# Stage 2 row maxima: PE transposes through PSUM replaced by 32×32 Vector-engine transposes in SBUF, with filler matmuls in the drain of the max pipeline

A Trainium2 kernel in raw Bass, reviewed for correctness before it was run.

## The reference

~~~python
import numpy as np
import jax
import jax.numpy as jnp
def _softmax(x, axis=-1):
    return jax.nn.softmax(x, axis=axis)
def _gelu(x):
    return jax.nn.gelu(x, approximate=True)
def _silu(x):
    return jax.nn.silu(x)
def _sigmoid(x):
    return jax.nn.sigmoid(x)
def _layernorm(x, axis=-1, eps=1e-05):
    m = jnp.mean(x, axis=axis, keepdims=True)
    v = jnp.var(x, axis=axis, keepdims=True)
    return (x - m) / jnp.sqrt(v + eps)
def _scatter_add(tgt, idx, src, axis=0):
    return tgt.at[idx].add(src)
def _segment_sum(src, seg, n):
    return jax.ops.segment_sum(src, seg, n)
kernel_name = 'mk_seq_preln_d1_jaxref_r4_a0181b'
def setup_inputs(seed: int=0):
    np.random.seed(seed)
    _w = jnp.asarray
    def _L0_attn_setup():
        import jax, jax.numpy as jnp
        import numpy as np
        import math
        D_MODEL = 256
        NUM_HEADS = 16
        D_K = D_MODEL // NUM_HEADS
        THETA = 10000.0
        MAX_SEQ_LEN = 512
        B, S = (2, 512)
        def _trunc_normal(key, shape, std):
            x = jax.random.normal(key, shape, dtype=jnp.float32) * std
            return jnp.clip(x, -3.0 * std, 3.0 * std)
        def _rope(x):
            seq_len, d_k = (x.shape[-2], x.shape[-1])
            freqs = 1.0 / THETA ** (jnp.arange(0, d_k, 2, dtype=jnp.float32) / d_k)
            angles = jnp.arange(seq_len, dtype=jnp.float32)[:, None] * freqs[None, :]
            cos, sin = (jnp.cos(angles), jnp.sin(angles))
            x_even, x_odd = (x[..., 0::2], x[..., 1::2])
            x_even_rot = x_even * cos - x_odd * sin
            x_odd_rot = x_even * sin + x_odd * cos
            out = jnp.stack([x_even_rot, x_odd_rot], axis=-1)
            return out.reshape(x.shape)
        key = jax.random.key(seed)
        kx, kq, kk, kv, ko = jax.random.split(key, 5)
        std = math.sqrt(2.0 / (D_MODEL + D_MODEL))
        return {'x': jax.random.normal(kx, (B, S, D_MODEL), dtype=jnp.float32), 'Wq': _trunc_normal(kq, (D_MODEL, D_MODEL), std), 'Wk': _trunc_normal(kk, (D_MODEL, D_MODEL), std), 'Wv': _trunc_normal(kv, (D_MODEL, D_MODEL), std), 'Wo': _trunc_normal(ko, (D_MODEL, D_MODEL), std)}
    _L0_attn_in = _L0_attn_setup()
    def _L0_ffn_setup():
        import jax, jax.numpy as jnp
        import numpy as np
        B, S, D = (4, 512, 256)
        N_EXPERTS, EXPERT_SIZE = (16, 64)
        WIDTH = N_EXPERTS * EXPERT_SIZE
        key = jax.random.key(seed)
        k_x, k_w1, k_w2, k_g = jax.random.split(key, 4)
        x = jax.random.normal(k_x, (B, S, D), dtype=jnp.float32)
        w1 = jax.random.normal(k_w1, (D, WIDTH), dtype=jnp.float32) / np.sqrt(D).astype(np.float32)
        b1 = jnp.zeros((WIDTH,), dtype=jnp.float32)
        w2 = jax.random.normal(k_w2, (WIDTH, D), dtype=jnp.float32) / np.sqrt(WIDTH).astype(np.float32)
        b2 = jnp.zeros((D,), dtype=jnp.float32)
        return {'x': x, 'w1': w1, 'b1': b1, 'w2': w2, 'b2': b2}
    _L0_ffn_in = _L0_ffn_setup()
    _d = {'L0_attn_x': _L0_attn_in['x'], 'L0_attn_Wq': _L0_attn_in['Wq'], 'L0_attn_Wk': _L0_attn_in['Wk'], 'L0_attn_Wv': _L0_attn_in['Wv'], 'L0_attn_Wo': _L0_attn_in['Wo'], 'L0_ffn_w1': _L0_ffn_in['w1'], 'L0_ffn_b1': _L0_ffn_in['b1'], 'L0_ffn_w2': _L0_ffn_in['w2'], 'L0_ffn_b2': _L0_ffn_in['b2']}
    _x0 = _d['L0_attn_x']
    _d['L0_attn_x'] = jax.random.normal(jax.random.fold_in(jax.random.key(seed), 1), (4, 2048, 256), dtype=_x0.dtype)
    del _x0
    return _d
def reference(L0_attn_x, L0_attn_Wq, L0_attn_Wk, L0_attn_Wv, L0_attn_Wo, L0_ffn_w1, L0_ffn_b1, L0_ffn_w2, L0_ffn_b2):
    def _L0_attn_ref(x, Wq, Wk, Wv, Wo):
        import jax, jax.numpy as jnp
        import numpy as np
        import math
        D_MODEL = 256
        NUM_HEADS = 16
        D_K = D_MODEL // NUM_HEADS
        THETA = 10000.0
        MAX_SEQ_LEN = 512
        B, S = (2, 512)
        def _trunc_normal(key, shape, std):
            x = jax.random.normal(key, shape, dtype=jnp.float32) * std
            return jnp.clip(x, -3.0 * std, 3.0 * std)
        def _rope(x):
            seq_len, d_k = (x.shape[-2], x.shape[-1])
            freqs = 1.0 / THETA ** (jnp.arange(0, d_k, 2, dtype=jnp.float32) / d_k)
            angles = jnp.arange(seq_len, dtype=jnp.float32)[:, None] * freqs[None, :]
            cos, sin = (jnp.cos(angles), jnp.sin(angles))
            x_even, x_odd = (x[..., 0::2], x[..., 1::2])
            x_even_rot = x_even * cos - x_odd * sin
            x_odd_rot = x_even * sin + x_odd * cos
            out = jnp.stack([x_even_rot, x_odd_rot], axis=-1)
            return out.reshape(x.shape)
        b, s, d = x.shape
        Q = jnp.einsum('bsd,ed->bse', x, Wq).reshape(b, s, NUM_HEADS, D_K).transpose(0, 2, 1, 3)
        K = jnp.einsum('bsd,ed->bse', x, Wk).reshape(b, s, NUM_HEADS, D_K).transpose(0, 2, 1, 3)
        V = jnp.einsum('bsd,ed->bse', x, Wv).reshape(b, s, NUM_HEADS, D_K).transpose(0, 2, 1, 3)
        Q = _rope(Q)
        K = _rope(K)
        scores = jnp.einsum('bhqd,bhkd->bhqk', Q, K) / math.sqrt(D_K)
        causal_mask = jnp.triu(jnp.ones((s, s), dtype=bool), k=1)
        scores = jnp.where(causal_mask[None, None], -jnp.inf, scores)
        attn = jax.nn.softmax(scores, axis=-1)
        out = jnp.einsum('bhqk,bhkd->bhqd', attn, V)
        out = out.transpose(0, 2, 1, 3).reshape(b, s, d)
        return jnp.einsum('bsd,ed->bse', out, Wo)
    def _L0_ffn_ref(x, w1, b1, w2, b2):
        import jax, jax.numpy as jnp
        import numpy as np
        B, S, D = (4, 512, 256)
        N_EXPERTS, EXPERT_SIZE = (16, 64)
        WIDTH = N_EXPERTS * EXPERT_SIZE
        h = jax.nn.relu(jnp.einsum('bsd,dw->bsw', x, w1) + b1)
        return jnp.einsum('bsw,wd->bsd', h, w2) + b2
    x = L0_attn_x
    x = x + _L0_attn_ref(_layernorm(x, axis=-1), L0_attn_Wq, L0_attn_Wk, L0_attn_Wv, L0_attn_Wo)
    x = x + _L0_ffn_ref(_layernorm(x, axis=-1), L0_ffn_w1, L0_ffn_b1, L0_ffn_w2, L0_ffn_b2)
    return x
_drawn_inputs = setup_inputs
def setup_inputs(seed=0):
    import zlib
    import numpy as np
    out = dict(_drawn_inputs(seed))
    spreads = {'L0_ffn_b1': (0.0, 0.1), 'L0_ffn_b2': (0.0, 0.1)}
    factors = {}
    for name, (base, spread) in spreads.items():
        noise = np.random.default_rng([zlib.crc32(name.encode()), seed]).standard_normal(out[name].shape)
        drawn = base * np.exp(spread * noise) if base else spread * noise
        out[name] = jnp.asarray(drawn.astype(out[name].dtype))
    for name, factor in factors.items():
        out[name] = (out[name] * factor).astype(out[name].dtype)
    return out
~~~

## The kernel before

This version passed the check below.

Parts that the change does not touch are left out, as marked.

~~~python
from contextlib import ExitStack
import numpy as np
import concourse.bass as bass
from concourse import mybir
ALU = mybir.AluOpType
ACT = mybir.ActivationFunctionType
AX = mybir.AxisListType
F32 = mybir.dt.float32
F16 = mybir.dt.float16
P = 128
B, S, D, H, F = 4, 2048, 256, 16, 1024
DK = D // H
CH = 512
NC = S // CH
TPC = CH // P
NCHUNK = B * NC
KD = D // P
KF = F // P
G = 4
NG = H // G
GC = G * DK
NIT = B * NG
EPS = 1e-5
SX = 64.0
SH = 16.0
SQK = SX * SX
ROLE_ROWS = 3 * DK
MAXROW = ROLE_ROWS
HROWS = 64
NP = G // 2
STEPS = [(c, kb) for c in range(NC) for kb in range(TPC * (c + 1))]
NS = len(STEPS)
CHUNK_END = [max(s for s in range(NS) if STEPS[s][0] == c) for c in range(NC)]
CHUNK_START = [min(s for s in range(NS) if STEPS[s][0] == c) for c in range(NC)]
UNITS = G * NS
NDIAG = NC * TPC
SUMS = G * S // P
MASKED = -1e30
LAG = NS // 2
def is_diagonal(s):
    c, kb = STEPS[s]
    return kb >= TPC * c
# ... lines 43 to 50 left out
MAX_TILES = max_tiles()
MAX_END = [max(m for m in range(NS) if MAX_TILES[m][0] // TPC == c) + 1 for c in range(NC)]
def terms(a_hi, a_lo, b_hi, b_lo):
    return ((a_hi, b_hi), (a_hi, b_lo), (a_lo, b_hi))
def load_m(sp, ops, qk_d, i, p):
    for j in range(G):
        rows = slice(HROWS * (j % 2), HROWS * (j % 2) + DK)
        for qk, dst in ((0, ops.mq[rows, p, j // 2]), (1, ops.mk[rows, p, j // 2])):
            src = qk_d[bass.ds(i, 1), 0, qk, DK * j:DK * (j + 1), :].rearrange("a r t -> (a r) t")
            sp.dma_start(dst, src).then_inc(ops.m_in[p], 16)
def load_a(sp, ops, qk_d, i, p):
    for qk, roles in ((0, (0, 1, 0)), (1, (0, 0, 1))):
        for r, hl in enumerate(roles):
            for jj in range(2):
                rows = slice(HROWS * jj + DK * r, HROWS * jj + DK * (r + 1))
                dst = (ops.ak if qk else ops.aq)[rows, p]
                src = qk_d[bass.ds(i, 1), hl, qk].rearrange("a (jp jj r) t -> (a jj) r jp t", jj=2, r=DK)
                sp.dma_start(dst, src[jj]).then_inc(ops.a_in[p], 16)
def load_x(sp, ops, x, n, p):
    sp.dma_start(ops.xin[:, p], x[bass.ds(n * CH, CH), :].rearrange("(t p) d -> p t d", p=P)).then_inc(ops.x_in[p], 16)
# ... lines 71 to 75 left out
def load_att(sp, ops, att_d, rinv_d, b, cc, p):
    for g in range(NG):
# ... lines 78 to 81 left out
        for dst, src in ((ops.o_in, out), (ops.r_in, rinv)):
            sp.dma_start(dst[rows, p, g // 2, :], src).then_inc(ops.att_in[p], 16)
def scale_outputs(nc, pool, ops, n, p, use):
    pool.wait_ge(ops.att_in[p], 16 * 2 * NG * (use + 1))
    nc.gpsimd.tensor_tensor(ops.o_in[:, p], ops.o_in[:, p], ops.r_in[:, p], ALU.mult).then_inc(ops.scaled, 1)
def hi_outputs(nc, act, ops, n, p):
    act.wait_ge(ops.scaled, n + 1)
# ... lines 89 to 92 left out
class Operands:
    def __init__(self, nc, ctx):
        self.mq = ctx.enter_context(nc.sbuf_tensor("mq", [P, 2, NP, S], F16))
        self.mk = ctx.enter_context(nc.sbuf_tensor("mk", [P, 2, NP, S], F16))
        self.aq = ctx.enter_context(nc.sbuf_tensor("aq", [P, 2, NP, S], F16))
        self.ak = ctx.enter_context(nc.sbuf_tensor("ak", [P, 2, NP, S], F16))
        self.ident = ctx.enter_context(nc.sbuf_tensor("ident_sb", [P, P], F32))
        self.mask = ctx.enter_context(nc.sbuf_tensor("mask_sb", [P, CH], F32))
        self.const_in = ctx.enter_context(nc.semaphore("const_in"))
        self.xin = ctx.enter_context(nc.sbuf_tensor("xin3", [P, 2, TPC, D], F32))
        self.att_hi = ctx.enter_context(nc.sbuf_tensor("att_hi", [P, 2, KD, CH], F16))
        self.att_lo = ctx.enter_context(nc.sbuf_tensor("att_lo", [P, 2, KD, CH], F16))
        self.o_in = ctx.enter_context(nc.sbuf_tensor("o_in", [P, 2, KD, CH], F32))
        self.r_in = ctx.enter_context(nc.sbuf_tensor("r_in", [P, 2, KD, CH], F32))
        self.scaled = ctx.enter_context(nc.semaphore("att_scaled"))
        self.att_hi_done = ctx.enter_context(nc.semaphore("att_hi_done"))
        self.att_lo_done = ctx.enter_context(nc.semaphore("att_lo_done"))
        self.x_in = [ctx.enter_context(nc.semaphore(f"x_in{p}")) for p in range(2)]
        self.att_in = [ctx.enter_context(nc.semaphore(f"att_in{p}")) for p in range(2)]
        self.m_in = [ctx.enter_context(nc.semaphore(f"m_in{p}")) for p in range(2)]
        self.a_in = [ctx.enter_context(nc.semaphore(f"a_in{p}")) for p in range(2)]
def stage1(nc, x, w_qkv, cos_d, sin_d, ident_d, mask_d, qk_d, v_d, ops):
    with ExitStack() as ctx:
        def sb(name, shape, dt):
            return ctx.enter_context(nc.sbuf_tensor(name, shape, dt))
        def sem(name):
            return ctx.enter_context(nc.semaphore(name))
        NW = 3 * D
# ... lines 121 to 140 left out
        ps = ctx.enter_context(nc.psum_tensor("s1_ps", [P, 8, CH], F32))
        XT_BANK, QK_BANK, V_BANK = 0, 2, 6
# ... lines 143 to 157 left out
        MANY = NC + 1
# ... lines 159 to 167 left out
        def _(sp):
# ... lines 169 to 175 left out
            load_x(0, 0)
            sp.dma_start(ops.ident[:], ident_d).then_inc(ident_in, 16)
            sp.dma_start(w_f[:], w_qkv.rearrange("(k p) n -> p k n", p=P)).then_inc(w_in, 16)
            load_x(1, 1)
            for dst, src in ((cos, cos_d), (sin, sin_d)):
                sp.dma_start(dst[:], src).then_inc(trig_in, 16)
            sp.dma_start(ops.mask[:], mask_d).then_inc(ops.const_in, 16)
            for n in range(2):
                sp.wait_ge(xn_done, n + 1)
                load_x(n + 2, n)
            def step(n, cc, b, first, left):
                for g in range(NG):
                    sp.wait_ge(rlo_done, NG * (n + 1) + g + 1)
                    for hl, src in ((1, r_lo), (0, r_hi)):
                        dst = qk_d[bass.ds(NG * b + g, 1), hl, :, :, cc * CH:(cc + 1) * CH].rearrange(
                            "a q r t -> (a q r) t")
                        sp.dma_start(dst, src[:, g, :]).then_inc(qk_out[g], 16)
                    if g == 1 and left > 4:
                        sp.wait_ge(xn_done, n + 3)
                        load_x(n + 4, cc % 2)
                for pair in range(2):
                    sp.wait_ge(v_copied, 2 * (n + 1) + pair + 1)
                    dst = v_d[:, TPC * cc + 2 * pair:TPC * cc + 2 * pair + 2, bass.ds(NG * b, NG), :].rearrange(
                        "p t g n -> p t (g n)")
                    sp.dma_start(dst, vst[:, pair].rearrange("p t h e -> p t (h e)")).then_inc(v_out[pair], 16)
                if left == NC:
                    sp.wait_ge(ops_preset, 4)
# ... lines 203 to 213 left out
        def _(pe):
# ... lines 215 to 230 left out
            def project_v(n, p):
                for pair in range(2):
                    pe.wait_ge(v_copied, 2 * n + pair + 1)
                    for t in range(2):
                        mm = [(xt, w, k) for xt, w in terms(xt_hi, xt_lo, w_hi, w_lo) for k in range(KD)]
                        for q, (xt, w, k) in enumerate(mm):
                            tt = 2 * pair + t
                            last = nc.tensor.matmul(ps[:, V_BANK + pair, t * D:(t + 1) * D],
                                                    xt[:, p, k, tt * P:(tt + 1) * P], w[:, k, 2 * D:3 * D],
                                                    start=q == 0, stop=q == len(mm) - 1)
                    last.then_inc(v_ready, 1)
            def step(n, cc, b, first, left):
# ... lines 243 to 256 left out
        def _(dve):
# ... lines 258 to 261 left out
            def aggregate(n, p):
# ... lines 263 to 267 left out
                dve.wait_ge(mv_done, n + 1)
                nc.vector.tensor_scalar(negmean[:, p, :], mv[:, p, :, 0], -1.0, None, ALU.mult).then_inc(mean_done, 1)
            def invert_std(n, p):
                dve.wait_ge(std_done, n + 1)
                nc.vector.reciprocal(rstd[:, p, :], std[:, p, :]).then_inc(rstd_done, 1)
            def split_xt(n, p):
                dve.wait_ge(xhi_done, n + 1)
                for k in range(KD):
                    last = nc.vector.tensor_tensor(xt_lo[:, p, k], ps[:, XT_BANK + k], xt_hi[:, p, k], ALU.subtract)
                last.then_inc(xlo_done, 1)
            def rope(n, cc, g):
                tok = slice(cc * CH, (cc + 1) * CH)
                dve.wait_ge(qk_ready, NG * n + g + 1)
                dve.wait_ge(rlo_done, NG * n + g + 1)
                nc.vector.tensor_tensor(rot_a[:, g], ps[:, QK_BANK + g], cos[:, tok], ALU.mult)
                nc.vector.stream_shuffle(rot_b[:, g], ps[:, QK_BANK + g], [r ^ 1 for r in range(32)]
                                         ).then_inc(rot_read, 1)
            def split_rot(n, g):
# ... lines 286 to 309 left out
            for n in range(2):
                statistics(n, n, 0)
                aggregate(n, n)
                if n == 1:
                    nc.vector.memset(ops.ak[:].bitcast(F32), float(np.full(2, SQK, np.float16).view(np.float32)[0])
                                     ).then_inc(ops_preset, 1)
                invert_std(n, n)
            split_xt(0, 0)
            dve.wait_ge(whi_done, 1)
            nc.vector.scalar_tensor_tensor(w_lo[:].rearrange("p k n -> p (k n)"), w_f[:].rearrange("p k n -> p (k n)"),
                                           SX, w_hi[:].rearrange("p k n -> p (k n)"), ALU.mult, ALU.subtract
                                           ).then_inc(w_done, 1)
            dve.wait_ge(trig_in, 32)
# ... lines 323 to 326 left out
        def _(pool):
            nc.gpsimd.memset(vst[:], 1.0 / SX).then_inc(v_preset, 1)
            for buffer in (ops.mq, ops.mk, ops.aq):
                nc.gpsimd.memset(buffer[:].bitcast(F32), 0.0).then_inc(ops_preset, 1)
            pool.wait_ge(trig_in, 32)
            with pool.Fori(0, B) as b:
                for cc in range(NC):
                    for g in range(NG):
                        u = NG * (NC * b + cc) + g
                        tok = slice(cc * CH, (cc + 1) * CH)
                        pool.wait_ge(rot_read, u + 1 + NG)
                        nc.gpsimd.tensor_tensor(rot_b[:, g], rot_b[:, g], sin[:, tok], ALU.mult).then_inc(rotsin_done, 1)
                        pool.wait_ge(rotsin_done, u + 1)
                        nc.gpsimd.tensor_tensor(rot_a[:, g], rot_a[:, g], rot_b[:, g], ALU.add).then_inc(rot_done, 1)
        @block.scalar
        def _(act):
# ... lines 343 to 359 left out
            def hi_xt(n, p):
                act.wait_ge(xt_ready, n + 1)
                for k in range(KD):
                    last = nc.scalar.copy(xt_hi[:, p, k], ps[:, XT_BANK + k])
                last.then_inc(xhi_done, 1)
            def hi_rot(n, g):
# ... lines 366 to 368 left out
            def stage_v(n, pair):
                act.wait_ge(v_ready, 2 * n + pair + 1)
                act.wait_ge(v_out[pair], 16 * (n + 1))
                nc.scalar.activation(vst[:, pair, :, :, 0:DK],
                                     ps[:, V_BANK + pair].rearrange("p (t h e) -> p t h e", t=2, e=DK),
                                     ACT.Copy, scale=1.0 / SQK).then_inc(v_copied, 1)
            def step(n, cc, b, first, left):
                p = cc % 2
# ... lines 377 to 397 left out
                    act.wait_ge(w_in, 16)
                    nc.scalar.activation(w_hi[:], w_f[:], ACT.Copy, scale=SX).then_inc(whi_done, 1)
                    hi_xt(0, 0)
            act.wait_ge(v_preset, 1)
            steps(step, act)
            hi_rot(NCHUNK - 1, 2)
            stage_v(NCHUNK - 1, 0)
            hi_rot(NCHUNK - 1, 3)
            stage_v(NCHUNK - 1, 1)
def stage2(nc, x, qk_d, v_d, att_d, rinv_d, weight_ds, weights, ops):
    with ExitStack() as ctx:
        def sb(name, shape, dt):
            return ctx.enter_context(nc.sbuf_tensor(name, shape, dt))
        def sem(name):
            return ctx.enter_context(nc.semaphore(name))
        ident, mask = ops.ident, ops.mask
        mq, mk, aq, ak, m_in, a_in = ops.mq, ops.mk, ops.aq, ops.ak, ops.m_in, ops.a_in
        v = sb("s2_v", [P, 2, S // P, G, 2 * DK], F32)
        part = sb("s2_part", [P, NC, 2, NP, TPC, NC], F32)
        qmax = sb("s2_qmax", [P, NC, G * TPC], F32)
        nrow = sb("s2_nrow", [G * TPC, NC, P], F16)
        prob = sb("s2_prob", [P, 2, G, CH], F32)
        o_sb = sb("s2_o", [P, 2, CH], F32)
        sums = sb("s2_sums", [P, 2, SUMS], F32)
        rinv = sb("s2_rinv", [P, 2, SUMS], F32)
        w_f = [sb(f"s2_w{q}_f", hi.shape, F32) for q, (hi, lo) in enumerate(weights)]
        ps = ctx.enter_context(nc.psum_tensor("s2_ps", [P, 8, CH], F32))
        M_BANK, NM, S_BANK, SB, O_BANK = 0, 4, 4, 3, 7
        A_DMAS = 2 * 3 * 2
        part_preset = sem("s2_part_preset")
        v_in = [sem(f"s2_v_in{p}") for p in range(2)]
        m_ready, m_read = sem("s2_m_ready"), sem("s2_m_read")
        qmax_done = sem("s2_qmax_done")
        w_in, w_scaled, whi_done, w_done = sem("s2_w_in"), sem("s2_w_scaled"), sem("s2_whi_done"), sem("s2_w_done")
        masking, selecting = sem("s2_masking"), sem("s2_selecting")
        rows_in = [sem(f"s2_rows_in{c}") for c in range(NC)]
        s_ready, p_done, mask_done = sem("s2_s_ready"), sem("s2_p_done"), sem("s2_mask_done")
        pv_done, o_copied = sem("s2_pv_done"), sem("s2_o_copied")
        sums_in, rinv_done, rinv_out = sem("s2_sums_in"), sem("s2_rinv_done"), sem("s2_rinv_out")
        y_out = [sem(f"s2_y_out{p}") for p in range(2)]
        ROWS_TILES = 2
        ROWS_DMAS = G
        RINV_STEP = CHUNK_START[2] + 4
        LATE = NC - 1
        ST = G * NS
        STEPS_M = NIT * NS
        def rows_after(t):
            return [(t // NS, c) for c in range(NC) if t % NS == MAX_END[c]] if t % NS else \
                [(t // NS - 1, c) for c in range(NC) if t > 0 and MAX_END[c] == NS]
        rows_before = [0]
        for t in range(STEPS_M + 1):
            rows_before.append(rows_before[-1] + len(rows_after(t)))
        def m_use(t, j):
            return G * t + j + ROWS_TILES * rows_before[t]
        def rows_use(i, c):
            t = NS * i + MAX_END[c]
            return G * min(t + 1, STEPS_M) + ROWS_TILES * (rows_before[t] + rows_after(t).index((i, c)))
        def bank_of(use):
            return M_BANK + use % NM
        def s_bank(s, j):
            return S_BANK + (G * s + j) % SB
        def read_before(i, s, j):
            u = G * s + j
            last_in_bank = u - SB if u >= SB else max(t for t in range(ST) if t % SB == u) - ST
            return ST * i + last_in_bank + 1
        RANK = [sum(e < MAX_END[c] for e in MAX_END) for c in range(NC)]
        def crosses_diagonal(qt, kc):
            return kc == qt // TPC
        block = ctx.enter_context(nc.Block())
        @block.sync
        def _(sp):
            def load_v(i, p):
                sp.dma_start(v[:, p].rearrange("p k j e -> p k (j e)"),
                             v_d[:, :, bass.ds(i, 1), :].rearrange("p k a n -> p k (a n)")).then_inc(v_in[p], 16)
            def rows(i, c):
                sp.wait_ge(m_read, NM + rows_use(i, c) + ROWS_TILES)
                for j in range(G):
                    row = HROWS * (j % 2) + MAXROW
                    k = TPC * (NP * (j % 2) + j // 2)
                    sp.dma_start(aq[row:row + 1, i % 2, j // 2, c * CH:(c + 1) * CH], nrow[k:k + TPC, c, :]
                                 ).then_inc(rows_in[c], 16)
            def store(i, c):
                sp.wait_ge(o_copied, NC * i + c + 1)
                dst = att_d[bass.ds(i, 1), :, c * CH:(c + 1) * CH].rearrange("a p t -> (a p) t")
                sp.dma_start(dst, o_sb[:, c % 2]).then_inc(y_out[c % 2], 16)
            def load_sums(i):
                for q in range(2):
                    sp.wait_ge(y_out[q], 16 * (i + 1) * NC // 2)
                sp.dma_start(sums[:, i % 2], sums_of(att_d, i)).then_inc(sums_in, 16)
            def store_rinv(i):
                sp.wait_ge(rinv_done, i + 1)
                sp.dma_start(rows_of(rinv_d, i), rinv[:, i % 2]).then_inc(rinv_out, 16)
            def iteration(i, p, first=False, last=False, load2=True):
                if not first:
                    store(i - 1, NC - 1)
                rows(i, 1)
                if not last:
                    if not first:
                        sp.wait_ge(pv_done, NS * i + 2)
                    load_a(sp, ops, qk_d, i + 1, 1 - p)
                    load_v(i + 1, 1 - p)
                rows(i, 2)
                if not first:
                    load_sums(i - 1)
# ... lines 502 to 505 left out
                if load2:
                    sp.wait_ge(m_ready, m_use(NS * (i + 1) - 1, G - 1) + 1)
                    load_m(sp, ops, qk_d, i + 2, p)
                rows(i, 3)
                if last:
                    for q in range(2):
# ... lines 512 to 517 left out
                if not last:
                    rows(i + 1, 0)
            load_v(0, 0)
            for dst, src in zip(w_f, weight_ds):
                sp.dma_start(dst[:], src.rearrange("(k p) n -> p k n", p=P)).then_inc(w_in, 16)
            rows(0, 0)
            iteration(0, 0, first=True)
            for i in range(1, NIT - 3, 2):
                iteration(i, 1)
                iteration(i + 1, 0)
            iteration(NIT - 3, 1)
            iteration(NIT - 2, 0, load2=False)
            iteration(NIT - 1, 1, last=True, load2=False)
            store(NIT - 1, NC - 1)
            for p in range(2):
                sp.wait_ge(y_out[p], 16 * NIT * NC // 2)
            sp.wait_ge(rinv_out, 16 * (NIT - 1))
        @block.tensor
        def _(pe):
            def max_pair(t, pair):
                p, use = t // NS % 2, m_use(t, 2 * pair)
                if pair == 0 and t % NS == 0:
                    pe.wait_ge(m_in[p], 128 * (t // NS // 2 + 1))
                qt, kc = MAX_TILES[t % NS]
                w = min(CH, (qt + 1) * P - kc * CH)
                for jj in range(2):
                    rows = slice(HROWS * jj, HROWS * (jj + 1))
                    if crosses_diagonal(qt, kc):
                        pe.wait_ge(m_read, use + jj + 1)
                    elif jj == 0:
                        pe.wait_ge(m_read, use + 2)
                    nc.tensor.matmul(ps[:, bank_of(use + jj), 0:w], mq[rows, p, pair, qt * P:(qt + 1) * P],
                                     mk[rows, p, pair, kc * CH:kc * CH + w], start=True, stop=True).then_inc(m_ready, 1)
            def max_rows(i, c):
                use = rows_use(i, c)
                pe.wait_ge(qmax_done, NC * i + RANK[c] + 1)
                pe.wait_ge(m_read, use + ROWS_TILES)
                nc.tensor.transpose(ps[0:G * TPC, bank_of(use), 0:P], qmax[:, c, :], ident[:]
                                    ).then_inc(m_ready, ROWS_TILES)
            def score_tile(i, p, s, j):
                c, kb = STEPS[s]
                q0 = max(0, kb - TPC * c) * P
                pe.wait_ge(p_done, G + read_before(i, s, j))
                rows = slice(HROWS * (j % 2), HROWS * (j % 2 + 1))
                nc.tensor.matmul(ps[:, s_bank(s, j), q0:CH], ak[rows, p, j // 2, kb * P:(kb + 1) * P],
                                 aq[rows, p, j // 2, c * CH + q0:(c + 1) * CH], start=True, stop=True
                                 ).then_inc(s_ready, 1)
            def pv_step(i, p, s, part):
                c, kb = STEPS[s]
                q0 = max(0, kb - TPC * c) * P
                half = (CH - q0) // 2
                if part == 0:
                    if kb == 0:
                        pe.wait_ge(o_copied, NC * i + c)
                    if is_diagonal(s):
                        pe.wait_ge(mask_done, G * (NDIAG * i + diagonals(s) + 1))
                    else:
                        pe.wait_ge(p_done, ST * i + G * s + G + G)
                cols = slice(q0 + half * part, q0 + half * (part + 1))
                for j in range(G):
                    last = nc.tensor.matmul(ps[32 * j:32 * j + 32, O_BANK, cols], v[:, p, kb, j, :],
                                            prob[:, s % 2, j, cols], start=kb == 0 and part == 0,
                                            stop=kb == TPC * (c + 1) - 1 and part == 1)
                if part == 1:
                    last.then_inc(pv_done, 1)
            def value_step(i, p, s, part):
                if s > 0:
                    pv_step(i, p, s - 1, part)
                elif i > 0:
                    pv_step(i - 1, 1 - p, NS - 1, part)
            def iteration(i, p, use):
                pe.wait_ge(a_in[p], A_DMAS * 16 * (use + 1))
                pe.wait_ge(v_in[p], 16 * (use + 1))
                for s in range(NS):
                    t = NS * i + s + LAG
                    if s in CHUNK_START:
                        pe.wait_ge(rows_in[STEPS[s][0]], 16 * ROWS_DMAS * (i + 1))
                    score_tile(i, p, s, 0)
                    score_tile(i, p, s, 1)
                    if t < STEPS_M:
                        max_pair(t, 0)
                    score_tile(i, p, s, 2)
                    value_step(i, p, s, 0)
                    score_tile(i, p, s, 3)
                    if t < STEPS_M:
                        max_pair(t, 1)
                    value_step(i, p, s, 1)
                    if t <= STEPS_M:
                        for of, c in rows_after(t):
                            max_rows(of, c)
            for t in range(LAG):
                for pair in range(NP):
                    max_pair(t, pair)
                for of, c in rows_after(t):
                    max_rows(of, c)
            for u in range(NIT // 2):
                iteration(2 * u, 0, u)
                iteration(2 * u + 1, 1, u)
            pv_step(NIT - 1, 1, NS - 1, 0)
            pv_step(NIT - 1, 1, NS - 1, 1)
        @block.vector
        def _(dve):
            def max_of_pair(t, pair):
                qt, kc = MAX_TILES[t % NS]
                use = m_use(t, 2 * pair)
                w = min(CH, (qt + 1) * P - kc * CH)
                if not crosses_diagonal(qt, kc):
                    dve.wait_ge(m_ready, use + 2)
                    nc.vector.tensor_reduce(part[:, qt // TPC, :, pair, qt % TPC, kc],
                                            ps[:, bank_of(use):bank_of(use) + 2, 0:w], AX.X, ALU.max).then_inc(m_read, 2)
                    return
                for jj in range(2):
                    bank = bank_of(use + jj)
                    dve.wait_ge(m_ready, use + jj + 1)
                    dve.sem_inc(masking, 1)
                    nc.vector.tensor_tensor_reduce(
                        out=ps[:, bank, 0:w], in0=ps[:, bank, 0:w], in1=mask[:, CH - w:CH], scale=1.0,
                        scalar=MASKED, op0=ALU.add, op1=ALU.max,
                        accum_out=part[:, qt // TPC, jj, pair, qt % TPC, kc:kc + 1]).then_inc(m_read, 1)
            def max_of_chunk(i, c):
                dve.wait_ge(m_read, NM + m_use(NS * i + MAX_END[c] - 1, G - 1) + 1)
                nc.vector.tensor_reduce(qmax[:, c, :], part[:, c].rearrange("p j n q k -> p (j n q) k"), AX.X, ALU.max
                                        ).then_inc(qmax_done, 1)
            def rows_out(i, c):
                use = rows_use(i, c)
                dve.wait_ge(m_ready, use + ROWS_TILES)
                dve.wait_ge(rows_in[c], 16 * ROWS_DMAS * i)
                nc.vector.tensor_scalar(nrow[:, c, :], ps[0:G * TPC, bank_of(use), 0:P], -1.0 / SQK, None, ALU.mult
                                        ).then_inc(m_read, ROWS_TILES)
            def invert_sums(i):
                dve.wait_ge(sums_in, 16 * (i + 1))
                if i > 1:
                    dve.wait_ge(rinv_out, 16 * (i - 1))
                nc.vector.reciprocal(rinv[:, i % 2], sums[:, i % 2]).then_inc(rinv_done, 1)
            def step(t):
                if t < STEPS_M:
                    max_of_pair(t, 0)
                if t <= STEPS_M:
                    for of, c in rows_after(t):
                        max_of_chunk(of, c)
                if t < STEPS_M:
                    max_of_pair(t, 1)
                if t <= STEPS_M:
                    for of, c in rows_after(t):
                        rows_out(of, c)
            dve.sem_inc(m_read, NM)
            nc.vector.memset(part[:], -3e38).then_inc(part_preset, 1)
            dve.wait_ge(ops.const_in, 16)
            dve.wait_ge(part_preset, 1)
            for t in range(LAG):
                step(t)
            for i in range(NIT):
                for s in range(NS):
                    step(NS * i + s + LAG)
                    if s == RINV_STEP and i > 0:
                        invert_sums(i - 1)
        @block.scalar
        def _(act):
            def copy_o(i, c):
                act.wait_ge(pv_done, NS * i + CHUNK_END[c] + 1 + 2)
                act.wait_ge(y_out[c % 2], 16 * (2 * i + c // 2))
                nc.scalar.copy(o_sb[:, c % 2], ps[:, O_BANK]).then_inc(o_copied, 1)
            def iteration(i, first=False):
                for s in range(NS):
                    c, kb = STEPS[s]
                    q0 = max(0, kb - TPC * c) * P
                    act.wait_ge(pv_done, NS * i + s + 1)
                    for j in range(G):
                        act.wait_ge(s_ready, ST * i + G * s + j + 1)
                        nc.scalar.activation(prob[:, s % 2, j, q0:CH], ps[:, s_bank(s, j), q0:CH], ACT.Exp,
                                             scale=1.0 / (SQK * DK ** 0.5)).then_inc(p_done, 1)
                    if s == 0 and not first:
                        copy_o(i - 1, NC - 1)
# ... lines 691 to 693 left out
            act.sem_inc(p_done, G)
            iteration(0, first=True)
            for u in range(NIT // 2 - 1):
                iteration(2 * u + 1)
# ... lines 698 to 703 left out
        def _(pool):
# ... lines 705 to 714 left out
            def iteration(i, last=False):
                for s in range(NS):
                    if is_diagonal(s):
                        mask_step(i, s)
                    if last and s == CHUNK_START[LATE] + 4:
                        for n in range(2):
                            scale_outputs(nc, pool, ops, n, n, 0)
            pool.wait_ge(w_in, 16 * len(w_f))
            for q, (f, (hi, lo)) in enumerate(zip(w_f, weights)):
                flat = "p k n -> p (k n)"
                f, hi, lo = f[:].rearrange(flat), hi[:].rearrange(flat), lo[:].rearrange(flat)
                nc.gpsimd.tensor_scalar(f, f, SX, None, ALU.mult).then_inc(w_scaled, 1)
                pool.wait_ge(w_scaled, q + 1)
                nc.gpsimd.tensor_copy(hi, f).then_inc(whi_done, 1)
# ... lines 729 to 734 left out
def stage3(nc, x, att_d, rinv_d, weights, b1, b2, out, ops):
    with ExitStack() as ctx:
        def sb(name, shape, dt):
            return ctx.enter_context(nc.sbuf_tensor(name, shape, dt))
        def sem(name):
            return ctx.enter_context(nc.semaphore(name))
# ... lines 741 to 744 left out
        eps = sb("s3_eps", [P, 1], F32)
        ident, xin, att_hi, att_lo, x_in = ops.ident, ops.xin, ops.att_hi, ops.att_lo, ops.x_in
        last_sums = sb("s3_last_sums", [P, SUMS], F32)
        last_rinv = sb("s3_last_rinv", [P, SUMS], F32)
# ... lines 749 to 754 left out
        rstd = sb("s3_rstd", [P, 2, TPC], F32)
        xt_hi, xt_lo = sb("s3_xt_hi", [P, 2, KD, CH], F16), sb("s3_xt_lo", [P, 2, KD, CH], F16)
        h_f = sb("s3_h_f", [P, 2, CH], F32)
        h_hi, h_lo = sb("s3_h_hi", [P, 2, KF, CH], F16), sb("s3_h_lo", [P, 2, KF, CH], F16)
        y = sb("s3_y", [P, 2, TPC, D], F32)
        ps = ctx.enter_context(nc.psum_tensor("s3_ps", [P, 8, CH], F32))
        A_BANK, XT_BANK, H_BANK, Y_BANK = 0, 2, 4, 6
# ... lines 762 to 771 left out
        NPAIR = NCHUNK // 2
        block = ctx.enter_context(nc.Block())
        @block.sync
        def _(sp):
# ... lines 776 to 798 left out
            for cc in range(NC):
                step(B - 1, cc, True)
            for p in range(2):
                sp.wait_ge(y_out[p], 32 * (NPAIR + 1))
        @block.tensor
        def _(pe):
            def project(n, p):
                pe.wait_ge(ops.att_lo_done, n + 1)
                for pair in range(2):
                    pe.wait_ge(x2_done, 2 * n + pair + 1)
                    for t in range(2):
                        tt = 2 * pair + t
                        mm = [(a, w, k) for a, w in terms(att_hi, att_lo, wo_hi, wo_lo) for k in range(KD)]
                        for q, (a, w, k) in enumerate(mm):
                            last = nc.tensor.matmul(ps[:, A_BANK + pair, t * D:(t + 1) * D],
                                                    a[:, p, k, tt * P:(tt + 1) * P], w[:, k],
                                                    start=q == 0, stop=q == len(mm) - 1)
                    last.then_inc(a_ready, 1)
            def transposes(n, p):
                pe.wait_ge(xn_done, n + 1)
                pe.wait_ge(xlo_done, n)
                for k in range(KD):
                    for t in range(TPC):
                        last = nc.tensor.transpose(ps[:, XT_BANK + k, t * P:(t + 1) * P],
                                                   xn[:, p, t, k * P:(k + 1) * P], ident[:])
                last.then_inc(xt_ready, 1)
            def ffn1(n, p):
                pe.wait_ge(xlo_done, n + 1)
                for f in range(KF):
                    pe.wait_ge(h_done, KF * n + f + 1)
                    mm = [(w, a, k) for w, a in terms(w1_hi, w1_lo, xt_hi, xt_lo) for k in range(KD)]
                    for q, (w, a, k) in enumerate(mm):
                        last = nc.tensor.matmul(ps[:, H_BANK + f % 2], w[:, k, f * P:(f + 1) * P], a[:, p, k],
                                                start=q == 0, stop=q == len(mm) - 1)
                    last.then_inc(h_ready, 1)
            def ffn2_tile(n, p, tt):
# ... lines 835 to 838 left out
                for q, (a, w, k) in enumerate(mm):
                    last = nc.tensor.matmul(ps[:, Y_BANK + pair, t * D:(t + 1) * D],
                                            a[:, p, k, tt * P:(tt + 1) * P], w[:, k],
                                            start=q == 0, stop=q == len(mm) - 1)
# ... lines 843 to 861 left out
        def _(dve):
            def residual(n, p, use):
                dve.wait_ge(x_in[p], 16 * (use + 1))
                for pair in range(2):
                    dve.wait_ge(a_ready, 2 * n + pair + 1)
                    dve.wait_ge(x2b_done, n + 1)
                    nc.vector.scalar_tensor_tensor(x2[:, p, 2 * pair:2 * pair + 2].rearrange("p t d -> p (t d)"),
                                                   ps[:, A_BANK + pair], 1.0 / SQK,
                                                   xin[:, p, 2 * pair:2 * pair + 2].rearrange("p t d -> p (t d)"),
                                                   ALU.mult, ALU.add).then_inc(x2_done, 1)
            def statistics(n, p):
                dve.wait_ge(x2_done, 2 * (n + 1) + 2)
# ... lines 874 to 898 left out
            def output(n, p, use, pair):
# ... lines 900 to 902 left out
                nc.vector.scalar_tensor_tensor(y[:, p, 2 * pair:2 * pair + 2].rearrange("p t d -> p (t d)"),
                                               ps[:, Y_BANK + pair], 1.0 / (SH * SX),
                                               x2b[:, p, 2 * pair:2 * pair + 2].rearrange("p t d -> p (t d)"),
                                               ALU.mult, ALU.add).then_inc(y_done, 1)
            def step(n, p, use, next_use, last=False):
                for f in range(KF):
# ... lines 909 to 924 left out
            dve.wait_ge(w_in, 32)
            nc.vector.tensor_scalar(b1_s[:], b1_in[:], SH, None, ALU.mult).then_inc(preset, 1)
            residual(0, 0, 0)
            statistics(0, 0)
# ... lines 929 to 938 left out
        def _(act):
# ... lines 940 to 948 left out
            def relu(n, f):
                act.wait_ge(h_ready, KF * n + f + 1)
                act.wait_ge(hlo_done, KF * n + f + 1)
                nc.scalar.activation(h_f[:, f % 2], ps[:, H_BANK + f % 2], ACT.Relu, bias=b1_s[:, f:f + 1],
                                     scale=SH / SQK).then_inc(h_done, 1)
            def step(n, p, last=False, prepare=True):
                for f in range(KF):
                    relu(n, f)
# ... lines 957 to 995 left out
def layer(nc, x, wqkv, wo, w1, b1, w2, b2, cos_d, sin_d, ident_d, mask_d, out):
    qk_d = nc.dram_tensor("qk_scratch", (NIT, 2, 2, GC, S), F16, kind="Internal").ap()
    v_d = nc.dram_tensor("v_scratch", (P, S // P, NIT, G * 2 * DK), F32, kind="Internal").ap()
    att_d = nc.dram_tensor("att_scratch", (NIT, P, S), F32, kind="Internal").ap()
    rinv_d = nc.dram_tensor("rinv_scratch", (NIT, G, S), F32, kind="Internal").ap()
    with ExitStack() as ctx:
        weights = [[ctx.enter_context(nc.sbuf_tensor(f"{name}_{part}", [P, k, n], F16)) for part in ("hi", "lo")]
# ... lines 1003 to 1017 left out
def kernel(L0_attn_x, L0_attn_Wq, L0_attn_Wk, L0_attn_Wv, L0_attn_Wo, L0_ffn_w1, L0_ffn_b1, L0_ffn_w2, L0_ffn_b2):
# ... lines 1019 to 1034 left out
    args = [nc.dram_tensor(name, a.shape, mybir.dt.from_np(a.dtype), kind="ExternalInput").ap()
            for name, a in arrays.items()]
    out = nc.dram_tensor("out", (B * S, D), F32, kind="ExternalOutput").ap()
# ... lines 1038 to 1041 left out
~~~

## The change

The change takes the transposition of the per-query score maxima off the Tensor engine and out of the four M banks. Each chunk's maxima are padded to 32 columns, turned by the Vector engine in 32×32 blocks, scaled into `nrow` one step later, and sent to the `aq` bias rows by sixteen small DMAs instead of four. M-bank use numbering becomes a plain `G * t + j`. Once no max tiles are left, filler matmuls on diagonal steps keep the PE array busy.

~~~diff
--- before.py
+++ after.py
@@ -409,14 +409,16 @@
         def sb(name, shape, dt):
             return ctx.enter_context(nc.sbuf_tensor(name, shape, dt))
         def sem(name):
             return ctx.enter_context(nc.semaphore(name))
-        ident, mask = ops.ident, ops.mask
+        mask = ops.mask
+        TURN = 32
         mq, mk, aq, ak, m_in, a_in = ops.mq, ops.mk, ops.aq, ops.ak, ops.m_in, ops.a_in
         v = sb("s2_v", [P, 2, S // P, G, 2 * DK], F32)
         part = sb("s2_part", [P, NC, 2, NP, TPC, NC], F32)
-        qmax = sb("s2_qmax", [P, NC, G * TPC], F32)
-        nrow = sb("s2_nrow", [G * TPC, NC, P], F16)
+        qmax = sb("s2_qmax", [P, NC, TURN], F32)
+        qmax_t = sb("s2_qmax_t", [P, NC, TURN], F32)
+        nrow = sb("s2_nrow", [P, NC, TURN], F16)
         prob = sb("s2_prob", [P, 2, G, CH], F32)
         o_sb = sb("s2_o", [P, 2, CH], F32)
         sums = sb("s2_sums", [P, 2, SUMS], F32)
         rinv = sb("s2_rinv", [P, 2, SUMS], F32)
@@ -426,42 +428,35 @@
         A_DMAS = 2 * 3 * 2
         part_preset = sem("s2_part_preset")
         v_in = [sem(f"s2_v_in{p}") for p in range(2)]
         m_ready, m_read = sem("s2_m_ready"), sem("s2_m_read")
-        qmax_done = sem("s2_qmax_done")
+        qmax_preset, qmax_done, turned, nrow_done = sem("s2_qmax_preset"), sem("s2_qmax_done"), sem("s2_turned"), sem("s2_nrow_done")
         w_in, w_scaled, whi_done, w_done = sem("s2_w_in"), sem("s2_w_scaled"), sem("s2_whi_done"), sem("s2_w_done")
         masking, selecting = sem("s2_masking"), sem("s2_selecting")
         rows_in = [sem(f"s2_rows_in{c}") for c in range(NC)]
         s_ready, p_done, mask_done = sem("s2_s_ready"), sem("s2_p_done"), sem("s2_mask_done")
         pv_done, o_copied = sem("s2_pv_done"), sem("s2_o_copied")
         sums_in, rinv_done, rinv_out = sem("s2_sums_in"), sem("s2_rinv_done"), sem("s2_rinv_out")
         y_out = [sem(f"s2_y_out{p}") for p in range(2)]
-        ROWS_TILES = 2
-        ROWS_DMAS = G
+        ROWS_DMAS = G * P // TURN
         RINV_STEP = CHUNK_START[2] + 4
         LATE = NC - 1
         ST = G * NS
         STEPS_M = NIT * NS
-        def rows_after(t):
+        RANK = [sum(e < MAX_END[c] for e in MAX_END) for c in range(NC)]
+        def ended(t):
             return [(t // NS, c) for c in range(NC) if t % NS == MAX_END[c]] if t % NS else \
                 [(t // NS - 1, c) for c in range(NC) if t > 0 and MAX_END[c] == NS]
-        rows_before = [0]
-        for t in range(STEPS_M + 1):
-            rows_before.append(rows_before[-1] + len(rows_after(t)))
         def m_use(t, j):
-            return G * t + j + ROWS_TILES * rows_before[t]
-        def rows_use(i, c):
-            t = NS * i + MAX_END[c]
-            return G * min(t + 1, STEPS_M) + ROWS_TILES * (rows_before[t] + rows_after(t).index((i, c)))
+            return G * t + j
         def bank_of(use):
             return M_BANK + use % NM
         def s_bank(s, j):
             return S_BANK + (G * s + j) % SB
         def read_before(i, s, j):
             u = G * s + j
             last_in_bank = u - SB if u >= SB else max(t for t in range(ST) if t % SB == u) - ST
             return ST * i + last_in_bank + 1
-        RANK = [sum(e < MAX_END[c] for e in MAX_END) for c in range(NC)]
         def crosses_diagonal(qt, kc):
             return kc == qt // TPC
         block = ctx.enter_context(nc.Block())
         @block.sync
@@ -469,14 +464,16 @@
             def load_v(i, p):
                 sp.dma_start(v[:, p].rearrange("p k j e -> p k (j e)"),
                              v_d[:, :, bass.ds(i, 1), :].rearrange("p k a n -> p k (a n)")).then_inc(v_in[p], 16)
             def rows(i, c):
-                sp.wait_ge(m_read, NM + rows_use(i, c) + ROWS_TILES)
+                sp.wait_ge(nrow_done, NC * i + RANK[c] + 1)
                 for j in range(G):
                     row = HROWS * (j % 2) + MAXROW
                     k = TPC * (NP * (j % 2) + j // 2)
-                    sp.dma_start(aq[row:row + 1, i % 2, j // 2, c * CH:(c + 1) * CH], nrow[k:k + TPC, c, :]
-                                 ).then_inc(rows_in[c], 16)
+                    dst = aq[row:row + 1, i % 2, j // 2, c * CH:(c + 1) * CH].rearrange(
+                        "a (q u x) -> a u q x", u=P // TURN, x=TURN)
+                    for u in range(P // TURN):
+                        sp.dma_start(dst[:, u], nrow[TURN * u + k:TURN * u + k + TPC, c, :]).then_inc(rows_in[c], 16)
             def store(i, c):
                 sp.wait_ge(o_copied, NC * i + c + 1)
                 dst = att_d[bass.ds(i, 1), :, c * CH:(c + 1) * CH].rearrange("a p t -> (a p) t")
                 sp.dma_start(dst, o_sb[:, c % 2]).then_inc(y_out[c % 2], 16)
@@ -547,14 +544,14 @@
                     elif jj == 0:
                         pe.wait_ge(m_read, use + 2)
                     nc.tensor.matmul(ps[:, bank_of(use + jj), 0:w], mq[rows, p, pair, qt * P:(qt + 1) * P],
                                      mk[rows, p, pair, kc * CH:kc * CH + w], start=True, stop=True).then_inc(m_ready, 1)
-            def max_rows(i, c):
-                use = rows_use(i, c)
-                pe.wait_ge(qmax_done, NC * i + RANK[c] + 1)
-                pe.wait_ge(m_read, use + ROWS_TILES)
-                nc.tensor.transpose(ps[0:G * TPC, bank_of(use), 0:P], qmax[:, c, :], ident[:]
-                                    ).then_inc(m_ready, ROWS_TILES)
+            def filler_pair(p, s, pair):
+                qt, kc = MAX_TILES[(s + LAG) % NS]
+                for jj in range(2):
+                    rows = slice(HROWS * jj, HROWS * (jj + 1))
+                    nc.tensor.matmul(ps[:, M_BANK + 2 * pair + jj], mq[rows, p, pair, qt * P:(qt + 1) * P],
+                                     mk[rows, p, pair, 0:CH], start=True, stop=True)
             def score_tile(i, p, s, j):
                 c, kb = STEPS[s]
                 q0 = max(0, kb - TPC * c) * P
                 pe.wait_ge(p_done, G + read_before(i, s, j))
@@ -589,28 +586,29 @@
                 pe.wait_ge(a_in[p], A_DMAS * 16 * (use + 1))
                 pe.wait_ge(v_in[p], 16 * (use + 1))
                 for s in range(NS):
                     t = NS * i + s + LAG
+                    if t == STEPS_M:
+                        pe.wait_ge(m_read, NM + m_use(STEPS_M, 0))
                     if s in CHUNK_START:
                         pe.wait_ge(rows_in[STEPS[s][0]], 16 * ROWS_DMAS * (i + 1))
                     score_tile(i, p, s, 0)
                     score_tile(i, p, s, 1)
                     if t < STEPS_M:
                         max_pair(t, 0)
+                    elif is_diagonal(s):
+                        filler_pair(p, s, 0)
                     score_tile(i, p, s, 2)
                     value_step(i, p, s, 0)
                     score_tile(i, p, s, 3)
                     if t < STEPS_M:
                         max_pair(t, 1)
+                    elif is_diagonal(s):
+                        filler_pair(p, s, 1)
                     value_step(i, p, s, 1)
-                    if t <= STEPS_M:
-                        for of, c in rows_after(t):
-                            max_rows(of, c)
             for t in range(LAG):
                 for pair in range(NP):
                     max_pair(t, pair)
-                for of, c in rows_after(t):
-                    max_rows(of, c)
             for u in range(NIT // 2):
                 iteration(2 * u, 0, u)
                 iteration(2 * u + 1, 1, u)
             pv_step(NIT - 1, 1, NS - 1, 0)
@@ -634,37 +632,40 @@
                         out=ps[:, bank, 0:w], in0=ps[:, bank, 0:w], in1=mask[:, CH - w:CH], scale=1.0,
                         scalar=MASKED, op0=ALU.add, op1=ALU.max,
                         accum_out=part[:, qt // TPC, jj, pair, qt % TPC, kc:kc + 1]).then_inc(m_read, 1)
             def max_of_chunk(i, c):
-                dve.wait_ge(m_read, NM + m_use(NS * i + MAX_END[c] - 1, G - 1) + 1)
-                nc.vector.tensor_reduce(qmax[:, c, :], part[:, c].rearrange("p j n q k -> p (j n q) k"), AX.X, ALU.max
-                                        ).then_inc(qmax_done, 1)
+                dve.wait_ge(m_read, NM + m_use(NS * i + MAX_END[c], 0))
+                nc.vector.tensor_reduce(qmax[:, c, 0:G * TPC], part[:, c].rearrange("p j n q k -> p (j n q) k"), AX.X,
+                                        ALU.max).then_inc(qmax_done, 1)
+            def turn_chunk(i, c):
+                dve.wait_ge(qmax_done, NC * i + RANK[c] + 1)
+                nc.vector.transpose(qmax_t[:, c, :], qmax[:, c, :]).then_inc(turned, 1)
             def rows_out(i, c):
-                use = rows_use(i, c)
-                dve.wait_ge(m_ready, use + ROWS_TILES)
+                dve.wait_ge(turned, NC * i + RANK[c] + 1)
                 dve.wait_ge(rows_in[c], 16 * ROWS_DMAS * i)
-                nc.vector.tensor_scalar(nrow[:, c, :], ps[0:G * TPC, bank_of(use), 0:P], -1.0 / SQK, None, ALU.mult
-                                        ).then_inc(m_read, ROWS_TILES)
+                nc.vector.tensor_scalar(nrow[:, c, :], qmax_t[:, c, :], -1.0 / SQK, None, ALU.mult).then_inc(nrow_done, 1)
             def invert_sums(i):
                 dve.wait_ge(sums_in, 16 * (i + 1))
                 if i > 1:
                     dve.wait_ge(rinv_out, 16 * (i - 1))
                 nc.vector.reciprocal(rinv[:, i % 2], sums[:, i % 2]).then_inc(rinv_done, 1)
             def step(t):
                 if t < STEPS_M:
                     max_of_pair(t, 0)
-                if t <= STEPS_M:
-                    for of, c in rows_after(t):
-                        max_of_chunk(of, c)
+                for i, c in ended(t - 1):
+                    rows_out(i, c)
+                for i, c in ended(t):
+                    max_of_chunk(i, c)
                 if t < STEPS_M:
                     max_of_pair(t, 1)
-                if t <= STEPS_M:
-                    for of, c in rows_after(t):
-                        rows_out(of, c)
+                for i, c in ended(t):
+                    turn_chunk(i, c)
             dve.sem_inc(m_read, NM)
             nc.vector.memset(part[:], -3e38).then_inc(part_preset, 1)
+            nc.vector.memset(qmax[:], 0.0).then_inc(qmax_preset, 1)
             dve.wait_ge(ops.const_in, 16)
             dve.wait_ge(part_preset, 1)
+            dve.wait_ge(qmax_preset, 1)
             for t in range(LAG):
                 step(t)
             for i in range(NIT):
                 for s in range(NS):
~~~

## The check

The check is the build for the chip, then a run in the instruction-level simulator with its race detector on. The run must end, and the outputs must be finite and agree with the reference within bounds. The ways it can end:

A. it passes
B. a data race: two accesses to the same memory (SBUF, PSUM or DRAM) that nothing orders, a PSUM bank conflict among them
C. a semaphore race: a wait that different increments can meet, or an increment or clear that is not ordered with a wait and can change what the wait sees
D. deadlock or hang: instructions wait on each other for ever, whether the build finds the cycle, the simulator stops, or the run times out
E. NaN or inf turns up in an output or on the way
F. wrong values: finite, but they differ from the reference by more than the check allows
G. a read of memory that was never written or still holds another tile's data, or an access out of bounds
H. the build refuses the kernel: no space, an operand or instruction that the hardware rules do not allow, or a check of the builder such as low-precision accumulation
I. the chip stops the program with an error

## The review, before the run

Constants: NS = 40, NIT = 16, STEPS_M = 640, LAG = 20, NM = 4, G = 4.

**Layout of the turned maxima.** The Trainium skill's VectorE page says the DVE transposes 32×32 blocks independently, so `qmax_t[32u+col, c, x] = qmax[32u+x, c, col]`. Column `k+q` belongs to head j and query tile q. The destination view `"a (q u x) -> a u q x"` puts element (q, x) of slice u at query 128q+32u+x, which matches `nrow[TURN * u + k:TURN * u + k + TPC, c, :]`. Element counts agree (4·32). The old code already paired a [1, 512] destination with a [4, 128] source. Safe.

**Uninitialised reads.** Columns 16..31 of `qmax` are read by the transpose. They are covered by `memset(qmax[:], 0.0)` and the wait on `qmax_preset`. Safe.

**Space.** Per partition, the old `qmax` plus `nrow` took 256+1024 bytes. The new three buffers take 512+512+256. No growth.

**qmax, qmax_t, nrow.**
- `turn_chunk` waits on `qmax_done` and `rows_out` waits on `turned`. Each is counted as `NC * i + RANK[c] + 1` and incremented in that order by one engine.
- `nrow` is rewritten only after `rows_in[c]` reaches 256·i.
- The next transpose into `qmax_t` follows the previous read in DVE order. It is also ordered through `nrow_done`, the DMAs, PE's `rows_in` wait and a later `m_ready`.

**rows_in.** G·4 = 16 DMAs of 16 give 256 per chunk and iteration. PE waits for 16·16·(i+1). Matches.

**aq rows 48 and 112.** The DMA for iteration i follows a `rows_out` that sits behind `m_ready` of a tile PE issues in iteration i-1. The readers of iteration i-2 are therefore finished.

**M banks.** Use u waits for `m_read` ≥ u+1, which is the release of use u-4. Pairs stay on even banks. Fillers start after `pe.wait_ge(m_read, NM + m_use(STEPS_M, 0))` = 2564, the full total, so no DVE read is left in those banks. They read `mq`/`mk` half 1, which is not reloaded after iteration 13's `load_m`.

**Lateness of rows_out.** It now follows `max_of_pair(t, 0)` one step after the chunk ends. If the chunks end in plain order (4, 12, 24, 40), PE has issued that tile before it waits on `rows_in[c]`. No cycle there.

**Tail of the DVE loop: least trust.** DVE calls `step(NS * i + s + LAG)` for every s, so t runs up to 600+39+20 = 659. The old `step` guarded its chunk work with `if t <= STEPS_M:`. The new one loops over `ended(t)` and `ended(t - 1)` with no guard, and `ended` has no upper bound either. For t = 640+m with 0 < m < 20, it returns `(16, c)` whenever `MAX_END[c] == m`. That iteration does not exist.

Such a c must exist, although `max_tiles` is not shown. In the version that passed, PE waits on `rows_in[0]` at s = 0 of iteration 0, having issued only `max_rows` for t < LAG. So `MAX_END[0]` ≤ 19, and in plain tile order it is 4.

At t = 644 DVE therefore emits `max_of_chunk(16, 0)`, which waits for `m_read` ≥ NM + m_use(644, 0) = 4 + 2576 = 2580. `m_read` gets 4 preset increments plus 4 for each of 640 tiles, so it stops at 2564. The visible increments come only from DVE's own `sem_inc` and `max_of_pair`, and `max_of_pair` is still guarded by `t < STEPS_M`. The shortfall is 16, or 4·MAX_END[0] in general.

DVE blocks at i = 15, s = 24. Its useful work is already issued: `invert_sums(14)` at s = 16 and `rows_out(15, 3)` at t = 641. The other engines can finish their stage 2 programs, but DVE never leaves the block and stage 3 cannot get its work.

**Numerics.** The scale -1/SQK and the f16 rounding are unchanged.

**Remaining build doubt.** It is limited to whether `nc.vector.transpose` takes fp32 at [128, 32] and whether the [1, 4, 32] against [4, 32] DMA shapes are accepted.

Chances: A 3%, B 2%, C 1%, D 89%, E 0.5%, F 1%, G 0.5%, H 2.5%, I 0.5%.
Forecast: D

## The result

The version deadlocked.

~~~text
DeadlockException: Deadlock detected!
simulate(): machine quiescent with 7 timeline(s) still parked — deadlock:
  core 0 I-24963: parked on SemWait { wait: SyncWait { sync_type: semaphore, id: 151, ant_name: Some("s2_m_read"), wait_mode: sem_ge_imm, wait_value: Some(2580), wait_reg: None }, receive_overhead_ns: 7 }
  core 0 I-24965: parked on DeviceAcquire { device: Engine { engine: DVE, component: WAIT_STAGE }, role: OTHER, parts: DeviceParts { mask: 65535, mode: 0 } }
  core 0 I-24967: parked on DeviceAcquire { device: Engine { engine: DVE, component: WAIT_STAGE }, role: OTHER, parts: DeviceParts { mask: 65535, mode: 0 } }
  core 0 I-34033: parked on SemWait { wait: SyncWait { sync_type: semaphore, id: 97, ant_name: Some("barrier_Pool_Activation_PE_DVE_SP_release"), wait_mode: sem_ge_imm, wait_value: Some(1), wait_reg: None }, receive_overhead_ns: 4 }
  core 0 I-34035: parked on SemWait { wait: SyncWait { sync_type: semaphore, id: 97, ant_name: Some("barrier_Pool_Activation_PE_DVE_SP_release"), wait_mode: sem_ge_imm, wait_value: Some(1), wait_reg: None }, receive_overhead_ns: 12 }
  core 0 I-34039: parked on SemWait { wait: SyncWait { sync_type: semaphore, id: 97, ant_name: Some("barrier_Pool_Activation_PE_DVE_SP_release"), wait_mode: sem_ge_imm, wait_value: Some(1), wait_reg: None }, receive_overhead_ns: 0 }
  core 0 I-34041: parked on SemWait { wait: SyncWait { sync_type: semaphore, id: 96, ant_name: Some("barrier_Pool_Activation_PE_DVE_SP_gather"), wait_mode: sem_ge_imm, wait_value: Some(4), wait_reg: None }, receive_overhead_ns: 8 }
  The program has branches, so an instruction said to be still to come may never run.
  Core 0: DVE is stuck at I-24963 (TensorReduce, kernel.py:637): s2_m_read (Sem151) is 2564 and must be >= 2580. Everything found on this core that adds to it has run; DVE I-24954 (TensorReduce, kernel.py:624) is the last in program order.
  Core 0: ACT is stuck at I-34033 (EventSemaphore, just after kernel.py:89): barrier_Pool_Activation_PE_DVE_SP_release (Sem97) is 0 and must be >= 1. PL I-34042 (EventSemaphore, just before kernel.py:980) would add 4, but comes 1 instruction after I-34041, where PL is stuck; 1 more instruction would add to it.
  Core 0: PE is stuck at I-34035 (EventSemaphore, just before kernel.py:814): barrier_Pool_Activation_PE_DVE_SP_release (Sem97) is 0 and must be >= 1. PL I-34042 (EventSemaphore, just before kernel.py:980) would add 4, but comes 1 instruction after I-34041, where PL is stuck; 1 more instruction would add to it.
[cut]
~~~

## The repair

A later version passed the same check. Against the failing version:

~~~diff
--- before.py
+++ after.py
@@ -438,20 +438,20 @@
         sums_in, rinv_done, rinv_out = sem("s2_sums_in"), sem("s2_rinv_done"), sem("s2_rinv_out")
         y_out = [sem(f"s2_y_out{p}") for p in range(2)]
         ROWS_DMAS = G * P // TURN
         RINV_STEP = CHUNK_START[2] + 4
         LATE = NC - 1
         ST = G * NS
         STEPS_M = NIT * NS
         RANK = [sum(e < MAX_END[c] for e in MAX_END) for c in range(NC)]
         def ended(t):
-            return [(t // NS, c) for c in range(NC) if t % NS == MAX_END[c]] if t % NS else \
-                [(t // NS - 1, c) for c in range(NC) if t > 0 and MAX_END[c] == NS]
+            return [(i, c) for i in (t // NS - 1, t // NS) for c in range(NC)
+                    if 0 <= i < NIT and t == NS * i + MAX_END[c]]
         def m_use(t, j):
             return G * t + j
         def bank_of(use):
             return M_BANK + use % NM
         def s_bank(s, j):
             return S_BANK + (G * s + j) % SB
         def read_before(i, s, j):
             u = G * s + j
             last_in_bank = u - SB if u >= SB else max(t for t in range(ST) if t % SB == u) - ST
~~~

## Why

**The fault.** The old `step` ran its chunk work only under `if t <= STEPS_M:`. The change dropped that guard from the chunk loops and left `ended`, the renamed `rows_after`, with no upper limit on the iteration. `for i, c in ended(t):` now also runs in the drain of the max pipeline.

The DVE loop calls `step(NS * i + s + LAG)` for every `i` in `range(NIT)` and `s` in `range(NS)`. With NS = 40, NIT = 16 and LAG = 20, t reaches 600 + 39 + 20 = 659, while STEPS_M = 640. For t above 640, `t // NS` is 16, and `ended` returns `(16, c)` wherever `t % NS == MAX_END[c]`. There is no iteration 16.

**The arithmetic.** `m_read` starts with `dve.sem_inc(m_read, NM)`, which is 4. `max_of_pair` adds two per pair, so 4 per tile, and it stays guarded by `t < STEPS_M`. The final value is 4 + 4·640 = 2564, the value the tool prints.

The stuck `TensorReduce` needs 2580. In `max_of_chunk` the wait is `NM + m_use(NS * i + MAX_END[c], 0)`. At i = 16 this is 4 + 4·(640 + MAX_END[c]), so MAX_END[c] = 4. The call is therefore made at t = 644, which is i = 15, s = 24 of the DVE loop.

The line numbers agree. Thirteen lines separate the `tensor_reduce` in `max_of_pair` from the one in `max_of_chunk`, and the tool puts the last increment at line 624 and the stuck instruction at line 637.

**Who waits for whom.** In DVE's order, every `max_of_pair` precedes the stuck reduction. The tool says everything found that adds to `s2_m_read` has run. No engine holds the missing increments back. They belong to tiles that are never emitted.

Two further DVE timelines are parked for the engine's wait stage. PE and ACT have finished stage 2 and wait for the barrier's release at its end. PL is parked on the barrier's gather count, one instruction before it would post that release. DVE cannot arrive at the barrier because it is still inside stage 2.

**The repair.** Its only edit is the body of `ended`. It now tries `i` in `(t // NS - 1, t // NS)` and keeps a pair only if `0 <= i < NIT and t == NS * i + MAX_END[c]`.

At t = 644, i = 16 fails the range test and i = 15 would need MAX_END[c] = 44, so the list is empty. At t = 640 the chunk with MAX_END equal to NS is still returned as iteration 15, and `ended(t - 1)` returns it again at t = 641 for `rows_out`. The real work is kept.

This is a cure: the spurious reduction, transpose and scaling are no longer emitted. Nothing else changed and the check passed, so the DVE transposes, the sixteen row DMAs and the filler matmuls were not at fault.

A guard in `step` should also do: `t <= STEPS_M` for `ended(t)`, and `t - 1 <= STEPS_M` for `ended(t - 1)` (not run).

**Not settled.** `max_tiles` is left out, so the message fixes MAX_END[c] = 4 without naming the chunk. Chunk 0, with four pairs of query tile and key chunk where the others have eight or more, is the natural reading. Whether a second chunk would also have blocked later depends on that order. The tool text is cut after its line on PE, so its own lines on PL and on the engine behind I-34039 are not seen.

## On a chip

Yes, the kernel would hang on a chip too: neither the printed code nor the tool shows a further increment that could bring `m_read` from 2564 to 2580. The Trainium skill's page on debugging hangs lists unsatisfiable semaphore waits as a cause of kernel hangs, and the run would end in an execution timeout; this was not run on a chip.

## The review in hindsight

The review was right, and its numbers match the tool's: a wait for 2580 against a final 2564, by DVE in the reduction of `max_of_chunk`.

The deciding step was running the DVE loop to its last trip and comparing that with the dropped guard: "so t runs up to 600+39+20 = 659", followed by "The new one loops over `ended(t)` and `ended(t - 1)` with no guard". It then counted every visible increment of `m_read` against the wait.

It also closed the gap left by the unseen `max_tiles`. PE's wait on `rows_in[0]` in the passing version forces `MAX_END[0]` ≤ 19, so the phantom chunk must fall inside the drain whatever the tile order. The exact value 4 was taken from plain tile order, and the run bears it out. Its view that the other engines could finish stage 2 agrees with PE and ACT parked at the barrier.

## What to carry to other kernels

When a software pipeline runs ahead by a lag, evaluate each per-step helper at the last trip of every loop that calls it, drain steps included. A helper that maps a step to an (iteration, chunk) pair needs its own bound on the iteration, or a guard at every call whose step can run past the last iteration. When a rewrite removes a guard, compare every wait the new code can emit with the total of all increments: here the first to fail is 2580 against 2564.
